# A change to a kernel

A Trainium2 kernel in raw Bass. Each change is traced through the code before it is run; then its result is given, and at the end why.

## The inputs

From the reference program:

~~~python
kernel_name = 'mk_gnn_ffn_d1_gnn_r64_75e456'
~~~

The reference program's inputs, by name, type and shape:

~~~text
x: float32 [10000, 1024]
src: int32 [5000]
dst: int32 [5000]
L0_gnn_rms_w: float32 [1024]
L0_gnn_W_down: float32 [1024, 256]
L0_gnn_Wl: float32 [256, 256]
L0_gnn_Wr: float32 [256, 256]
L0_gnn_att: float32 [4, 64]
L0_gnn_W_up: float32 [256, 1024]
L0_ffn_expert_tokens: float32 [8, 1024]
L0_ffn_W1: float32 [8, 1024, 64]
L0_ffn_b1: float32 [8, 64]
L0_ffn_W2: float32 [8, 64, 64]
L0_ffn_b2: float32 [8, 64]
L0_ffn_W3: float32 [8, 64, 1024]
L0_ffn_b3: float32 [8, 1024]
~~~

## The kernel

This version passes the check below. Parts that the changes do not touch are left out, as marked.

~~~python
from contextlib import ExitStack
import concourse.bass as bass
from concourse import mybir
N, D = 10000, 1024
E = 5000
HID, H = 256, 4
HD = HID // H
NE, EH = 8, 64
P, J = 125, 4
G = P * J
NG = N // G
KD = D // 128
KH = HID // 128
# ... lines 14 to 19 stand in the diff
LN_EPS, RMS_EPS = 1e-5, 1e-6
SLOPE = 0.2
TABLE = N + E // 2
CPG = NC // NG
MAPW = 100
HV = HID + H
# ... lines 26 to 30 left out
def wait(engine, sem, value):
    if isinstance(value, int) and value <= 0:
        return
    engine.wait_ge(sem, value)
def build(nc, x, src, dst, rms_w, w_down, wl, wr, att, w_up, tok, w1, b1, w2, b2, w3, b3, out):
    ctx = ExitStack()
    with ctx:
# ... lines 38 to 41 left out
        def run_of(at, *items):
            made = []
            for name, shape, dt in items:
                made.append(put(name, shape, dt, at))
                size = 2 if dt == BF16 else 4
                for n in shape[1:]:
                    size *= n
                at += (size + 31) // 32 * 32
            return (*made, at)
        def sem(name):
            return ctx.enter_context(nc.semaphore(name))
        psum = ctx.enter_context(nc.psum_tensor("psum", [128, 8 * HALF], F32))
        bank = [psum[:, HALF * i:HALF * (i + 1)] for i in range(8)]
        table = nc.dram_tensor("node_table", [TABLE, 2 * HID], F32)
# ... lines 56 to 67 left out
        (att_bc, stat, mv, var, rstd, nbias, tok_st, b3_hl, expand, at1) = run_of(
            at0,
            ("att_bc", [P, HID], F32), ("stat", [P, J, 12], F32), ("mv", [P, 2, J, 2], F32),
            ("var", [P, 2, J], F32), ("rstd", [P, 2, J], F32), ("nbias", [P, 2, J], F32),
            ("tok_st", [128, KD, 128], F32R), ("b3_hl", [2 * NE, D], F32R), ("expand", [NE, NE * EH], F32R))
        wup_hi, wup_lo, w1_hi, w1_lo, at2 = run_of(
# ... lines 74 to 78 left out
        w2_hi, w2_lo, w3_hi, w3_lo, at3 = run_of(
# ... lines 80 to 83 left out
        (ax, axn, axt_hi, axt_lo, ht_hi, ht_lo, trow, wd_hi, wd_lo, wlr_hi, wlr_lo, a_end) = run_of(
# ... lines 85 to 88 left out
            ("trow", [P, 2, J * 2 * HID], F32),
            ("wd_hi", [128, KD, HID], F32R), ("wd_lo", [128, KD, HID], F32R),
            ("wlr_hi", [128, KH, 2 * HID], F32R), ("wlr_lo", [128, KH, 2 * HID], F32R))
        wd_raw = put("wd_raw", [128, KD, HID], F32, a_end - 2 * KH * 2 * HID * 4 - KD * HID * 4)
        wlr_raw = put("wlr_raw", [128, KH, 2 * HID], F32, a_end - KH * 2 * HID * 4)
        (idx_rows, idx_f, tok_rows, b3_raw, b3_hi, b3_lo, expand_raw, own_rows, _) = run_of(
            at1,
            ("idx_rows", [NC, 3, P + 1], I32), ("idx_f", [NC, 3, P + 1], F32), ("tok_rows", [NE, D], F32),
            ("b3_raw", [2 * NE, D], F32), ("b3_hi", [2 * NE, D], F32R), ("b3_lo", [2 * NE, D], F32),
            ("expand_raw", [NE, NE * EH], F32), ("own_rows", [MAPW, N // MAPW], I32))
# ... lines 99 to 108 stand in the diff
            ("rden", [P, CB, H], F32), ("psr", [P, 2, CB, H], F32), ("lsb", [NC, HV], F32), ("carry", [NC, HV], F32))
        (cx1, cxn, cxt_hi, cxt_lo, gl, h_hi, h_lo, agg, aggt_hi, aggt_lo, sc_t, w_t, score, beats, beats2, rank,
         wdup, c_end) = run_of(
            at3,
            ("cx1", [P, J, D], F32), ("cxn", [P, J, D], F32),
            ("cxt_hi", [128, 2, G], F32R), ("cxt_lo", [128, 2, G], F32R), ("gl", [128, MF, G], F32),
            ("h_hi", [128, MF, G], F32R), ("h_lo", [128, MF, G], F32R), ("agg", [P, J, HID], F32),
# ... lines 116 to 122 left out
        assert origin + max(a_end, b_end, c_end, at3) <= nc.sbuf_usable_end, (a_end, b_end, c_end)
        consts = sem("consts")
        raw_idx, raw_small, raw_wa, raw_wlr, raw_wc = (
            sem("raw_idx"), sem("raw_small"), sem("raw_wa"), sem("raw_wlr"), sem("raw_wc"))
        raw_dst_row, raw_w3 = sem("raw_dst_row"), sem("raw_w3")
        setup_v, setup_t, setup_s, setup_p = sem("setup_v"), sem("setup_t"), sem("setup_s"), sem("setup_p")
        first_loaded = [sem(f"first_loaded{j}") for j in range(J)]
        ax_loaded = [sem("ax_loaded0"), sem("ax_loaded1")]
        a_bn, a_aggr, a_var, a_rstd, a_nb = sem("a_bn"), sem("a_aggr"), sem("a_var"), sem("a_rstd"), sem("a_nb")
        a_xn, a_tp, a_hi, a_lo, a_mm = sem("a_xn"), sem("a_tp"), sem("a_hi"), sem("a_lo"), sem("a_mm")
# ... lines 133 to 146 stand in the diff
        rows_stored = [sem("rows_stored0"), sem("rows_stored1")]
        cx_loaded = [[sem(f"cx_loaded{par}_{j}") for j in range(J)] for par in range(2)]
        out_stored = [[sem(f"out_stored{par}_{j}") for j in range(J)] for par in range(2)]
        agg_loaded = sem("agg_loaded")
        c_tp, c_mm, c_atp, c_up, c_rs, c_w2, c_wtp, c_wx, c_w3 = (
            sem("c_tp"), sem("c_mm"), sem("c_atp"), sem("c_up"), sem("c_rs"), sem("c_w2"), sem("c_wtp"),
            sem("c_wx"), sem("c_w3"))
        c_hi, c_ahi, c_g1, c_h1hi, c_g2, c_h2hi, c_xn = (
            sem("c_hi"), sem("c_ahi"), sem("c_g1"), sem("c_h1hi"), sem("c_g2"), sem("c_h2hi"), sem("c_xn"))
        c_lo, c_alo, c_sc, c_h1lo, c_upv, c_w3v, c_rt, c_w, c_wt, c_wmul, c_h2lo = (
            sem("c_lo"), sem("c_alo"), sem("c_sc"), sem("c_h1lo"), sem("c_upv"), sem("c_w3v"), sem("c_rt"),
            sem("c_w"), sem("c_wt"), sem("c_wmul"), sem("c_h2lo"))
        c_h1lo_p = sem("c_h1lo_p")
        c_bn, c_aggr, c_var, c_rstd, c_nb = sem("c_bn"), sem("c_aggr"), sem("c_var"), sem("c_rstd"), sem("c_nb")
        turns, turns_p = sem("turns"), sem("turns_p")
        w3_split_s, w3_split_v = sem("w3_split_s"), sem("w3_split_v")
        x_g = x.rearrange("(g p j) d -> g p (j d)", p=P, j=J)
        out_g = out.rearrange("(g p j) d -> g p (j d)", p=P, j=J)
        t_g = table[0:N, :].rearrange("(g p j) d -> g p (j d)", p=P, j=J)
        t_half = table[:, :].rearrange("n (a d) -> (n a) d", a=2)
        t_edge = t_half[2 * N:2 * N + E, :].rearrange("(c p) d -> p c d", p=P)
        T_A, H_A, X_A = bank[0:4], bank[4:6], bank[6:8]
        ACC, T_C, Y = bank[0:4], bank[4:6], bank[6:8]
        UP_BANK = [Y[1]] * 5 + [Y[0], Y[1], Y[0]]
        DOWN_BANK = [ACC[0], ACC[1], Y[1], Y[0], ACC[2], ACC[3], Y[0], Y[1]]
# ... lines 172 to 179 stand in the diff
                body(par, par)
            with engine.Fori(1, last // 2 - 1) as i:
                for par in range(2):
                    body(2 * i + par, par)
            for par in range(2):
                body(last - 2 + par, par)
# ... lines 186 to 190 left out
        def _(sp):
            def load_x(g, par):
                wait(sp, a_xn, J * (g - 1))
                sp.dma_start(ax[0:SPLIT, par, :], x_g[g, 0:SPLIT, :]).then_inc(ax_loaded[par], 16)
                sp.dma_start(ax[SPLIT:P, par, :], x_g[g, SPLIT:P, :]).then_inc(ax_loaded[par], 16)
            for j in range(J):
                for rows in (slice(0, SPLIT), slice(SPLIT, P)):
                    sp.dma_start(ax[rows, 0, D * j:D * (j + 1)], x_g[0, rows, D * j:D * (j + 1)]
                                 ).then_inc(first_loaded[j], 16)
            sp.dma_start(wd_raw[:, :, :], w_down.rearrange("(k p) n -> p k n", p=128)).then_inc(raw_wa, 16)
            sp.dma_start(rmsw[:, :], rms_w.rearrange("(k p) -> p k", p=128),
                         allow_slow_non_contiguous=True).then_inc(raw_wa, 16)
            load_x(1, 1)
            sp.dma_start(wlr_raw[:, :, 0:HID], wl.rearrange("(k p) n -> p k n", p=128)).then_inc(raw_wlr, 16)
            sp.dma_start(wlr_raw[:, :, HID:], wr.rearrange("(k p) n -> p k n", p=128)).then_inc(raw_wlr, 16)
# ... lines 206 to 211 left out
            sp.dma_start(idx_rows[0:NC - 1, 2, 0:P],
                         dst[1:1 + (NC - 1) * P].rearrange("(c p) -> c p", p=P)).then_inc(raw_idx, 16)
            sp.dma_start(idx_rows[NC - 1:NC, 2, 0:P - 1],
                         dst[1 + (NC - 1) * P:E].rearrange("(c p) -> c p", c=1)).then_inc(raw_idx, 16)
# ... lines 216 to 218 left out
            sp.dma_start(att_bc[:, :], att.rearrange("h d -> (h d)").partition_broadcast(P)).then_inc(raw_small, 16)
# ... lines 220 to 223 left out
            def body(g, par):
                if has(g, 2):
                    load_x(g + 2, par)
            pairs(sp, body)
            sp.wait_ge(map_put, 16 * (1 + NC))
            sp.dma_start(from_idx[:, :, :],
                         where_from[0:N, :].rearrange("(g p j) a -> p g (j a)", p=P, j=J)).then_inc(map_loaded, 16)
# ... lines 231 to 233 left out
            for k in range(KD):
                sp.dma_start(w1_raw[:, k, :].rearrange("p (e h) -> p e h", e=NE),
                             w1[:, 128 * k:128 * (k + 1), :].rearrange("e p h -> p e h")).then_inc(raw_wc, 16)
            for par in range(2):
                sp.wait_ge(t_stored[par], 32 * (NG // 2))
# ... lines 239 to 248 stand in the diff
            sp.wait_ge(b_scan, 2)
            for q in range(2):
                sp.dma_start(max_t[:, q, :],
                             max_row[2 * q:2 * q + 2, :].rearrange("h (c p) -> h c p", p=P)).then_inc(b_rows, 16)
            def load_cx(g, par, j):
                for rows in (slice(0, SPLIT), slice(SPLIT, P)):
                    sp.dma_start(cx[par][rows, j, :], x_g[g, rows, D * j:D * (j + 1)]
                                 ).then_inc(cx_loaded[par][j], 16)
            sp.wait_ge(b_lsb, 2)
            sp.dma_start(xls[P:P + 1, :, :], carry[:, :]).then_inc(carry_put, 16)
            for j in range(J):
                load_cx(0, 0, j)
            def store_rows(b, par):
                sp.wait_ge(b_out, b + 1)
                sp.dma_start(t_edge[:, bass.ds(CB * b, CB), :], orow[:, par, :, :]).then_inc(rows_stored[par], 16)
            with sp.Fori(0, NB // 2) as i:
                for par in range(2):
                    store_rows(2 * i + par, par)
            for par in range(2):
                sp.wait_ge(rows_stored[par], 16 * (NB // 2))
# ... lines 269 to 294 left out
        def _(pool):
            pool.memset(idx_rows[:, :, :], -1)
            pool.memset(tok_st[:, :, :].bitcast(F32), 0.0)
            pool.memset(ident[:, :], 0.0).then_inc(consts, 1)
# ... lines 299 to 308 left out
            pool.iota(scat_idx[:, 0:1], [[0, 1]], base=N, channel_multiplier=1).then_inc(setup_p, 1)
# ... lines 310 to 321 left out
            pool.dma_start(where_from[0:N, :].rearrange("(p i) a -> p (i a)", p=MAPW), own_rows[:, :]
# ... lines 323 to 326 left out
            def body(g, par):
                if has(g, 2):
                    rstd_a(g + 2, par)
                if isinstance(g, int) and g == 0:
                    pool.wait_ge(setup_v, 9)
                pool.wait_ge(map_put, 16 * (CPG * g + 1))
                pool.sem_inc(turns_p, 1)
                pool.tensor_copy(idx_now[:, 0:CPG], scat_idx[:, bass.ds(CPG * g, CPG)])
                pool.tensor_copy(row_now[:, :], row_of_edge[:, bass.ds(CPG * g, CPG)]).then_inc(map_copied, 1)
                pool.wait_ge(map_copied, g + 1)
                pool.sem_inc(turns_p, 1)
                for q in range(CPG):
                    pool.wait_ge(map_put, 16 * (CPG * g + q + 1))
                    pool.sem_inc(turns_p, 1)
                    pool.indirect_dma_start(
                        out=where_from[:, :], out_offset=bass.IndirectOffsetOnAxis(ap=idx_now[:, q:q + 1], axis=0),
                        in_=row_now[:, q:q + 1], in_offset=None).then_inc(map_put, 16)
            rstd_a(0, 0)
            rstd_a(1, 1)
            pairs(pool, body)
# ... lines 347 to 368 stand in the diff
                pool.tensor_tensor(lo[:, :, :], raw[:, :, :], hi[:, :, :].bitcast(F32), ALU.subtract
                                   ).then_inc(w1_split_p, 1)
            for b in range(NB):
                pool.wait_ge(b_scaled, b + 1)
                rows = xld[:, CB * b:CB * (b + 1), :].rearrange("p c (h d) -> p c h d", h=H)
                pool.tensor_tensor(rows, rows,
                                   psr[:, b % 2, :, :].unsqueeze(3)
                                   .broadcast_to([P, CB, H, HD]), ALU.mult).then_inc(b_self, 1)
            pool.wait_ge(b_out, NB)
            pool.memset(w2_raw[:, :, :], 0.0).then_inc(consts, 1)
            def gather_rows(g):
                pool.tensor_copy(idx_now[:, :], from_idx[:, bass.ds(g, 1), :].rearrange("p g j -> p (g j)")
# ... lines 381 to 383 left out
                for j in range(J):
                    pool.indirect_dma_start(
                        out=agg[:, j, :], out_offset=None, in_=t_half,
                        in_offset=bass.IndirectOffsetOnAxis(ap=idx_now[:, j:j + 1], axis=0)
# ... lines 388 to 392 left out
            for par in range(2):
                pool.wait_ge(rows_stored[par], 16 * (NB // 2))
# ... lines 395 to 404 left out
                    pool.wait_ge(c_h1hi, MF * g + m + 1)
                    pool.tensor_tensor(h_lo[:, m, :], gl[:, m, :], h_hi[:, m, :].bitcast(F32),
                                       ALU.subtract).then_inc(c_h1lo_p, 1)
                if has(g, 1):
                    rstd_c(g + 1, 1 - par)
# ... lines 410 to 422 stand in the diff
                act.activation(axn[:, par, j, :], ax[:, par, D * j:D * (j + 1)], ACT.Identity,
                               bias=nbias[:, par, j:j + 1], scale=rstd[:, par, j:j + 1]).then_inc(a_xn, 1)
            def high(g, k):
                t = KD * g + k
                act.wait_ge(a_tp, t + 1)
                wait(act, a_mm, t - 3)
                act.activation(axt_hi[:, k % 4, :], T_A[k % 4][:, 0:G], ACT.Copy).then_inc(a_hi, 1)
            def body(g, par):
                norms = {5: (0,), 6: (1,), 7: (2, 3)} if isinstance(g, int) and g == 0 else {j + 2: (j,) for j in range(J)}
                for k in range(2, KD):
                    high(g, k)
                    for j in norms.get(k, ()):
                        if has(g, 1):
                            norm(g + 1, 1 - par, j)
                    if k == 5 and has(g, -2):
                        store_table(g - 2, par)
                for m in range(KH):
                    act.wait_ge(a_mm, KD * (g + 1))
                    wait(act, a_lr, J * (g - 1))
                    act.activation(ht_hi[:, par, m, :], H_A[m][:, 0:G], ACT.Copy).then_inc(a_hhi, 1)
                if has(g, -1):
                    empty_lr(g - 1, 1 - par, 0)
                if has(g, 1):
                    high(g + 1, 0)
                    high(g + 1, 1)
                if has(g, -1):
                    empty_lr(g - 1, 1 - par, 2)
            def empty_lr(g, par, j):
                act.wait_ge(a_lr, J * g + j + 1)
                wait(act, t_stored[par], 16 * (g - par))
                act.activation(trow[:, par, 2 * HID * j:2 * HID * (j + 1)], X_A[0][0:P, :],
                               ACT.Copy).then_inc(a_ev_s, 1)
            def store_table(g, par):
                act.wait_ge(a_ev_s, 2 * (g + 1))
                act.wait_ge(a_ev_v, 2 * (g + 1))
                act.dma_start(t_g[g, 0:SPLIT, :], trow[0:SPLIT, par, :]).then_inc(t_stored[par], 16)
                act.dma_start(t_g[g, SPLIT:P, :], trow[SPLIT:P, par, :]).then_inc(t_stored[par], 16)
            for j in range(J):
# ... lines 461 to 467 stand in the diff
            empty_lr(NG - 1, 1, 2)
            store_table(NG - 1, 1)
# ... lines 470 to 488 stand in the diff
                act.wait_ge(c_atp, KH * g + m + 1)
                wait(act, c_up, 8 * g)
                act.activation(aggt_hi[:, m, :], T_C[m][:, 0:G], ACT.Copy).then_inc(c_ahi, 1)
            def norm_c(g, par):
                for j in range(J):
                    act.wait_ge(c_nb, g + 1)
                    wait(act, c_tp, KD * g)
                    act.activation(cxn[:, j, :], cx[par][:, j, :], ACT.Identity,
                                   bias=nbias[:, par, j:j + 1], scale=rstd[:, par, j:j + 1]).then_inc(c_xn, 1)
            def high_x(g, k):
                t = KD * g + k
                act.wait_ge(c_tp, t + 1)
                wait(act, c_mm, t - 1)
                act.activation(cxt_hi[:, k % 2, :], T_C[k % 2][:, 0:G], ACT.Copy).then_inc(c_hi, 1)
            def gelu1(g, m):
                act.wait_ge(c_mm, KD * (g + 1))
                wait(act, c_h2lo, W2P * (g - 1) + m + 2)
                act.activation(gl[:, m, :], ACC[m][:, 0:G], ACT.Gelu, bias=b1c[:, m:m + 1]).then_inc(c_g1, 1)
                act.wait_ge(c_g1, MF * g + m + 1)
                wait(act, c_w3, 8 * g)
                act.activation(h_hi[:, m, :], gl[:, m, :], ACT.Copy).then_inc(c_h1hi, 1)
# ... lines 510 to 512 left out
            def high2(g, step):
                m, rows = WEIGHTING[step]
                act.wait_ge(c_wmul, W2P * g + step + 1)
                act.activation(h_hi[:, m, rows], gl[:, m, rows], ACT.Copy).then_inc(c_h2hi, 1)
            def body_c(g, par):
                for k in range(2, KD):
                    high_x(g, k)
                    if isinstance(g, int) and g == 0:
                        if k == 2:
                            act.wait_ge(raw_w3, 16 * 3)
                            act.activation(w2_hi[:, :, :], w2_raw[:, :, :], ACT.Copy).then_inc(w3_split_s, 1)
# ... lines 524 to 548 left out
        def _(dve):
# ... lines 550 to 553 left out
            def moments(g, par, bn_sem, aggr_sem, var_sem, scale, shift):
                dve.wait_ge(bn_sem, 8 * (g + 1))
                dve.sem_inc(turns, 1)
                for j in range(J):
                    last = dve.bn_aggr(mv[:, par, j, :], stat[:, j, :])
                last.then_inc(aggr_sem, 1)
                dve.wait_ge(aggr_sem, g + 1)
                dve.tensor_scalar(var[:, par, :], mv[:, par, :, 1], scale, shift, ALU.mult, ALU.add
                                  ).then_inc(var_sem, 1)
            def bias_of(g, par, rstd_sem, nb_sem):
                dve.wait_ge(rstd_sem, g + 1)
                dve.scalar_tensor_tensor(nbias[:, par, :], mv[:, par, :, 0], -1.0, rstd[:, par, :],
                                         ALU.mult, ALU.mult).then_inc(nb_sem, 1)
            def moments_a(g, par):
                moments(g, par, a_bn, a_aggr, a_var, 1.0 + RMS_EPS, LN_EPS * RMS_EPS)
            def bn_a(g, par, piece):
# ... lines 570 to 572 left out
                elif piece == 0:
                    dve.wait_ge(ax_loaded[par], 16 * (g + par))
                    wait(dve, a_aggr, g)
                bn(g, par, piece, ax[:, par, D * (piece // 2):D * (piece // 2 + 1)], a_bn)
            for piece in range(8):
                bn_a(0, 0, piece)
            moments_a(0, 0)
            bias_of(0, 0, a_rstd, a_nb)
            def low(g, k):
# ... lines 582 to 594 stand in the diff
                dve.wait_ge(setup_t, 1)
                dve.tensor_scalar(src_idx[:, :], X_A[0][0:P, 0:NC], 2.0, None, ALU.mult)
                dve.tensor_copy(dst_idx[:, :], X_A[0][0:P, NC:2 * NC])
                dve.tensor_copy(dst_col[:, :], X_A[0][0:P + 1, NC:2 * NC])
                dve.tensor_copy(dst_next_col[:, :], X_A[0][0:P, 2 * NC:3 * NC]).then_inc(setup_v, 1)
# ... lines 600 to 605 left out
                dve.tensor_scalar(fresh_c[:, :], fresh_c[:, :], FAR, None, ALU.mult)
                dve.tensor_tensor(dst_next_col[:, :], dst_next_col[:, :], dst_col[0:P, :],
                                  ALU.is_equal).then_inc(setup_v, 1)
                dve.tensor_scalar(eq_last[:, :], dst_col[0:P, :], -1.0, trash[:, 0:1], ALU.mult, ALU.add
                                  ).then_inc(setup_v, 1)
                dve.wait_ge(setup_v, 7)
                dve.tensor_tensor(dst_next_col[:, :], dst_next_col[:, :], eq_last[:, :],
                                  ALU.mult).then_inc(setup_v, 1)
                dve.wait_ge(setup_v, 8)
                dve.tensor_tensor(scat_idx[:, :], dst_col[0:P, :], dst_next_col[:, :], ALU.add
                                  ).then_inc(setup_v, 1)
            def experts_setup():
# ... lines 618 to 623 left out
                dve.tensor_scalar(dup_rest[:, :], dup_mask[:, :], -1.0, 1.0, ALU.mult, ALU.add)
# ... lines 625 to 630 left out
                dve.tensor_scalar(b3_lo[:, :], b3_lo[:, :], dup_rest[:, 0:1], None, ALU.mult).then_inc(b_split_v, 1)
                dve.wait_ge(b_split_v, 2)
                dve.scalar_tensor_tensor(b3_hl[:, :], b3_hi[:, :].bitcast(F32), dup_mask[:, 0:1], b3_lo[:, :],
                                         ALU.mult, ALU.add).then_inc(setup_v, 1)
            def empty_lr(g, par, j):
                dve.wait_ge(a_lr, J * g + j + 1)
                wait(dve, t_stored[par], 16 * (g - par))
                dve.tensor_copy(trow[:, par, 2 * HID * j:2 * HID * (j + 1)], X_A[1][0:P, :]).then_inc(a_ev_v, 1)
            def body(g, par):
                at_start = isinstance(g, int) and g == 0
                for k in range(2, KD):
                    low(g, k)
                    if at_start:
                        if k == 2:
                            for piece in range(8):
                                bn_a(1, 1, piece)
                            moments_a(1, 1)
# ... lines 648 to 654 stand in the diff
                            for piece in range(3 * (k - 5), min(3 * (k - 4), 8)):
                                bn_a(2, 0, piece)
                    elif has(g, 2):
                        bn_a(g + 2, par, k - 2)
                        if k >= 6:
                            bn_a(g + 2, par, k)
                for m in range(KH):
                    dve.wait_ge(a_hhi, KH * g + m + 1)
                    dve.tensor_tensor(ht_lo[:, par, m, :], H_A[m][:, 0:G],
                                      ht_hi[:, par, m, :].bitcast(F32), ALU.subtract).then_inc(a_hlo, 1)
                if has(g, 1):
                    low(g + 1, 0)
                if has(g, -1):
                    empty_lr(g - 1, 1 - par, 1)
                if has(g, 2):
                    moments_a(g + 2, par)
                if has(g, 1):
                    low(g + 1, 1)
                if has(g, 2):
                    bias_of(g + 2, par, a_rstd, a_nb)
                if has(g, -1):
                    empty_lr(g - 1, 1 - par, 3)
                if at_start:
                    dve.wait_ge(raw_small, 16 * 6)
                    indices_setup()
                    experts_setup()
            pairs(dve, body)
# ... lines 682 to 720 stand in the diff
                dve.wait_ge(b_max_t, q + 1)
                dve.tensor_copy(max_t[:, q, :], bank[q][0:2 * NC, 0:P]).then_inc(b_max, 1)
            dve.wait_ge(raw_dst_row, 16)
            dve.tensor_tensor(eq_last[:, :], dst_col[0:P, :], dst_row[0:P, P - 1:E:P], ALU.is_equal
                              ).then_inc(b_mask, 1)
            dve.scalar_tensor_tensor(earlier[:, 1:NC], dst_row[0:NC, P - 1:E - P:P], last_of_chunk[:, 0:1],
                                     earlier[:, 1:NC], ALU.is_equal, ALU.mult).then_inc(b_mask, 1)
            dve.wait_ge(b_zsel, 1)
            dve.wait_ge(b_mask, 1)
            dve.tensor_copy(zmat[:, :, :].rearrange("p a b -> p (a b)")[:, 0:NC * NC:NC + 1], eq_last[:, :]
                            ).then_inc(b_mask, 1)
            dve.wait_ge(b_fresh, 16 * H + 1)
            dve.wait_ge(b_rows, 32)
            dve.tensor_tensor_scan(max_row[:, :], fresh[:, 0:E], max_row[:, :], FAR, ALU.add, ALU.max
                                   ).then_inc(b_scan, 1)
            dve.wait_ge(b_scan, 1)
            dve.tensor_tensor_scan(max_row[:, ::-1], fresh[:, E:0:-1], max_row[:, ::-1], FAR, ALU.add, ALU.max
                                   ).then_inc(b_scan, 1)
            for kind in range(2):
                dve.wait_ge(b_back, 2)
                dve.tensor_tensor(pe_pair[:, kind, :, :], pe_pair[:, kind, :, :],
                                  bank[2][0:P, 0:H * NC].rearrange("p (h c) -> p h c", h=H),
                                  ALU.subtract).then_inc(b_max, 1)
            dve.wait_ge(b_max, 5)
            dve.tensor_copy(tot[:, :, :], pe_pair[:, 0, :, 0:CB]).then_inc(b_max, 1)
            dve.wait_ge(b_exp, 1)
            dve.tensor_copy(xls[0:P, :, HID:HV], pexp[:, 0, :, :].rearrange("p h c -> p c h"))
            def weigh(b, par):
                rows = xls[0:P, bass.ds(CB * b, CB), 0:HID].rearrange("p c (h d) -> p c h d", h=H)
                dve.tensor_tensor(rows, rows,
                                  pexp[:, 0, :, bass.ds(CB * b, CB)].rearrange("p h c -> p c h").unsqueeze(3)
                                  .broadcast_to([P, CB, H, HD]), ALU.mult).then_inc(b_v, 1)
# ... lines 753 to 755 left out
            def same_segment(b, par):
                wait(dve, b_num, b - 1)
# ... lines 758 to 764 left out
            dve.tensor_copy(lsb[:, :], bank[3][0:NC, 0:HV]).then_inc(b_lsb, 1)
            dve.wait_ge(b_l, 2)
            dve.tensor_copy(carry[:, :], bank[4][0:NC, 0:HV]).then_inc(b_lsb, 1)
            def finish(b, par):
# ... lines 769 to 776 left out
                wait(dve, b_self, b - 1)
                dve.tensor_tensor(psr[:, par, :, :], own, rden[:, :, :], ALU.mult).then_inc(b_scaled, 1)
                wait(dve, rows_stored[par], 8 * (b - par))
                dve.tensor_tensor(
                    orow[:, par, :, :].rearrange("p q (h d) -> p q h d", h=H),
                    sums[:, :, 0:HID].rearrange("p q (h d) -> p q h d", h=H),
                    rden[:, :, :].unsqueeze(3).broadcast_to([P, CB, H, HD]), ALU.mult).then_inc(b_den, 1)
            def add_own(b, par):
                dve.wait_ge(b_den, 3 * b + 3)
                dve.wait_ge(b_self, b + 1)
                dve.tensor_tensor(orow[:, par, :, :], orow[:, par, :, :], xld[:, bass.ds(CB * b, CB), :],
                                  ALU.add).then_inc(b_out, 1)
# ... lines 789 to 808 left out
            def residual(g, par, u, y):
# ... lines 810 to 814 left out
                dve.tensor_tensor(piece, piece, y[0:P, :], ALU.add).then_inc(c_upv, 1)
            def bn_c(g, par, u):
                if u == 0:
                    wait(dve, c_aggr, g)
# ... lines 819 to 826 left out
            def low2(g, step):
                m, rows = WEIGHTING[step]
# ... lines 829 to 831 left out
            def weight(g, step):
                m, rows = WEIGHTING[step]
# ... lines 834 to 837 left out
            def route(g):
# ... lines 839 to 842 left out
                dve.tensor_tensor(score[:, :, :], score[:, :, :], parts[:, :, NE:2 * NE], ALU.add).then_inc(c_rt, 1)
# ... lines 844 to 856 left out
                dve.tensor_reduce(rank[:, :, :], beats[:, :, :, :], AX.X, ALU.add).then_inc(c_w, 1)
# ... lines 858 to 861 left out
            def weights_t(g):
                dve.wait_ge(c_wtp, g + 1)
                wait(dve, c_w3, 8 * g)
                dve.tensor_copy(w_t[:, :], T_C[1][0:2 * NE, 0:G]).then_inc(c_wt, 1)
            def result(g, par, u):
# ... lines 867 to 869 left out
                dve.tensor_tensor(piece, piece, DOWN_BANK[u][0:P, :], ALU.add).then_inc(c_w3v, 1)
            def body_c(g, par):
# ... lines 872 to 894 left out
                wait(dve, c_rs, g)
# ... lines 896 to 943 left out
        def _(pe):
# ... lines 945 to 948 left out
            def small_setup():
                pe.wait_ge(setup_v, 3)
                for n in range(3):
                    last = pe.transpose(X_A[0][0:P + 1, NC * n:NC * (n + 1)], idx_f[:, n, :], ident[0:NC, 0:NC])
                last.then_inc(setup_t, 1)
                pe.wait_ge(raw_small, 16 * 6)
                for k in range(KD):
                    last = pe.transpose(X_A[1][:, NE * k:NE * (k + 1)], tok_rows[:, 128 * k:128 * (k + 1)],
                                        ident[0:NE, 0:NE])
                last.then_inc(setup_t, 1)
            def turn(g, par, k):
                t = KD * g + k
                wait(pe, a_lo, t - 3)
                if k == 0:
                    pe.wait_ge(a_xn, J * (g + 1))
                for j in range(J):
                    last = pe.transpose(T_A[k % 4][:, P * j:P * (j + 1)], axn[:, par, j, 128 * k:128 * (k + 1)],
                                        ident[0:P, 0:P])
                last.then_inc(a_tp, 1)
            def left_right(g, par, j):
# ... lines 969 to 972 left out
                wait(pe, a_ev_s if j % 2 == 0 else a_ev_v, 2 * g + j // 2)
                for m in range(KH):
                    rows = slice(P * j, P * (j + 1))
                    last = product(X_A[j % 2][0:P, :], (ht_hi[:, par, m, rows], ht_lo[:, par, m, rows]),
                                   (wlr_hi[:, m, :], wlr_lo[:, m, :]), m == 0, m == KH - 1)
                last.then_inc(a_lr, 1)
            def body(g, par):
                for k in range(KD):
                    if k + 2 < KD:
                        turn(g, par, k + 2)
                    pe.wait_ge(a_lo, KD * g + k + 1)
                    if k == 0:
                        wait(pe, a_hlo, KH * g)
                    for m in range(KH):
                        cols = slice(128 * m, 128 * (m + 1))
                        last = product(H_A[m][:, 0:G], (wd_hi[:, k, cols], wd_lo[:, k, cols]),
                                       (axt_hi[:, k % 4, :], axt_lo[:, k % 4, :]), k == 0, k == KD - 1)
                    last.then_inc(a_mm, 1)
                for j in range(J):
                    if has(g, -1):
                        left_right(g - 1, 1 - par, j)
                    if j < 2 and has(g, 1):
                        turn(g + 1, 1 - par, j)
                if isinstance(g, int) and g == 0:
                    small_setup()
            pe.wait_ge(consts, 2)
            turn(0, 0, 0)
            turn(0, 0, 1)
            pe.wait_ge(setup_v, 1)
# ... lines 1002 to 1022 stand in the diff
                             ident[0:P, 0:P]).then_inc(b_max_t, 1)
            pe.wait_ge(b_rows, 64)
            for q in range(2):
                pe.transpose(bank[2][0:P, 2 * NC * q:2 * NC * (q + 1)], max_t[:, q, :],
                             ident[0:2 * NC, 0:2 * NC]).then_inc(b_back, 1)
            pe.wait_ge(b_mask, 3)
            for c in range(NC):
                pe.wait_ge(b_v, c // CB + 1)
                last = pe.matmul(bank[3][0:NC, 0:HV], zmat[:, c, :], xls[0:P, c, :], start=c == 0,
                                 stop=c == NC - 1, skip_group_check=True)
            last.then_inc(b_l, 1)
            pe.wait_ge(b_lsb, 1)
            pe.matmul(bank[4][0:NC, 0:HV], earlier[:, :], lsb[:, :], start=True, stop=True,
                      skip_group_check=True).then_inc(b_l, 1)
            def segment_sums(b, par):
                pe.wait_ge(b_sb, b + 1)
                wait(pe, b_out, b - 1)
                for q in range(CB):
                    last = pe.matmul(bank[4 * par + q][0:P, 0:HV], smat[:, par, q, :],
                                     xls[:, bass.ds(CB * b + q, 1), :].rearrange("p c d -> p (c d)"),
                                     start=True, stop=True, skip_group_check=True)
                last.then_inc(b_num, 1)
# ... lines 1045 to 1050 left out
            def turn_c(g, k):
# ... lines 1052 to 1054 left out
                else:
                    wait(pe, c_wmul, W2P * g - 1 + k)
# ... lines 1057 to 1060 left out
                for j in range(J):
                    last = pe.transpose(T_C[k % 2][:, P * j:P * (j + 1)], cxn[:, j, 128 * k:128 * (k + 1)],
                                        ident[0:P, 0:P])
                last.then_inc(c_tp, 1)
            def turn_agg(g, m):
                if m == 0:
                    pe.wait_ge(agg_loaded, 16 * J * (g + 1))
                wait(pe, c_wmul, W2P * (g - 1) - 1 + m)
                for j in range(J):
                    last = pe.transpose(T_C[m][:, P * j:P * (j + 1)], agg[:, j, 128 * m:128 * (m + 1)],
                                        ident[0:P, 0:P])
                last.then_inc(c_atp, 1)
            def up(g, u, y):
                j, n = u // 2, u % 2
                for m in range(KH):
                    rows, cols = slice(P * j, P * (j + 1)), slice(HALF * n, HALF * (n + 1))
                    last = product(y[0:P, :], (aggt_hi[:, m, rows], aggt_lo[:, m, rows]),
                                   (wup_hi[:, m, cols], wup_lo[:, m, cols]), m == 0, m == KH - 1)
                last.then_inc(c_up, 1)
            def next_up(g, u):
                if u == 0:
                    pe.wait_ge(c_alo, KH * (g + 1))
                    wait(pe, c_w3v, 8 * (g - 1))
# ... lines 1084 to 1088 left out
            def hidden1(g, k):
                pe.wait_ge(c_lo, KD * g + k + 1)
                if k == 0:
                    wait(pe, c_w3v, 8 * g - 2)
# ... lines 1093 to 1096 left out
                if k == 0:
                    wait(pe, c_w3v, 8 * g - 1)
                pe.matmul(Y[0][:, 0:G], tok_st[:, k, :], cxt_hi[:, k % 2, :], start=k == 0, stop=False,
                          skip_group_check=True)
                pe.matmul(Y[0][:, 0:G], tok_st[:, k, :], cxt_lo[:, k % 2, :], start=False, stop=k == KD - 1,
                          skip_group_check=True).then_inc(c_mm, 1)
            def score_rows(g):
                pe.wait_ge(c_sc, g + 1)
                for j in range(J):
                    last = pe.transpose(T_C[0][0:P, 128 * j:128 * (j + 1)], sc_t[:, P * j:P * (j + 1)],
                                        ident[:, :])
                last.then_inc(c_rs, 1)
# ... lines 1109 to 1117 left out
            def weights_rows(g):
                pe.wait_ge(c_w, 3 * (g + 1))
                for j in range(J):
                    last = pe.transpose(T_C[1][0:2 * NE, P * j:P * (j + 1)],
                                        wdup[:, j, :, :].rearrange("p a e -> p (a e)"), ident[0:P, 0:P])
                last.then_inc(c_wtp, 1)
            def spread(g, m):
# ... lines 1125 to 1128 left out
                pe.matmul(T_C[m % 2][:, 0:G], expand[:, 128 * m:128 * (m + 1)], w_t[0:NE, :], start=True,
                          stop=True, skip_group_check=True).then_inc(c_wx, 1)
# ... lines 1131 to 1141 left out
            def down_part(g, u, m):
                j, n = u // 2, u % 2
                rows, cols = slice(P * j, P * (j + 1)), slice(HALF * n, HALF * (n + 1))
                last = product(DOWN_BANK[u][0:P, :], (h_hi[:, m, rows], h_lo[:, m, rows]),
                               (w3_hi[:, m, cols], w3_lo[:, m, cols]), False, m == MF - 1)
                if m == MF - 1:
                    last.then_inc(c_w3, 1)
# ... lines 1149 to 1194 left out
            for u in range(8):
                wait(pe, c_upv, u - 1)
# ... lines 1197 to 1218 left out
~~~

## The check

Each version is built for the chip and then run in the instruction-level simulator with its race detector on. The run must end, and the outputs must be finite and agree with the reference within bounds. A version can fail by a data race, a semaphore race, a deadlock, NaN or inf, wrong values, a read of memory that it has not written, or a refusal by the build. The simulator fills memory that was never written with NaN and refuses most reads of bytes that still belong to an earlier tile.

## Change 1, to the kernel above

~~~diff
--- before.py
+++ after.py
@@ -14,6 +14,9 @@
 MF = NE * EH // 128
 HALF = 512
 NC = E // P
+CG = 2
+NBG = NC // CG
+TD = 4
 CB = 4
 NB = NC // CB
 SPLIT = 112
@@ -99,10 +102,9 @@
         xls, xld, dst_row, at4 = run_of(
             at2, ("xls", [P + 1, NC, HV], F32), ("xld", [P, NC, HID], F32), ("dst_row", [P + 1, E], I32))
         td, msg, at5 = run_of(
-            at4, ("td", [P, 2, CB, 2 * HID], F32), ("msg", [P, 2, 2 * CB, HID], F32))
-        fresh, b_end = run_of(at5, ("fresh", [H, E + 8], BF16))
-        max_row, max_t, zmat, _ = run_of(
-            at4, ("max_row", [H, E], F32), ("max_t", [NC * 2, 2, P], F32), ("zmat", [P, NC, NC], F32))
+            at4, ("td", [P, TD, CG, 2 * HID], F32), ("msg", [P, 2, 2, CG, HID], F32))
+        fresh, zmat, b_end = run_of(at5, ("fresh", [H, E + 8], BF16), ("zmat", [P, NC, NC], F32))
+        max_row, max_t, _ = run_of(at4, ("max_row", [H, E], F32), ("max_t", [NC * 2, 2, P], F32))
         (smat, orow, tot, rden, psr, lsb, carry, _) = run_of(
             at4,
             ("smat", [P + 1, 2, CB, P], F32), ("orow", [P, 2, CB, HID], F32), ("tot", [P, CB, H], F32),
@@ -133,14 +135,15 @@
         a_hhi, a_hlo, a_lr = sem("a_hhi"), sem("a_hlo"), sem("a_lr")
         a_ev_s, a_ev_v = sem("a_ev_s"), sem("a_ev_v")
         t_stored = [sem("t_stored0"), sem("t_stored1")]
-        gathered = [sem("gathered0"), sem("gathered1")]
+        gathered = [sem(f"gathered{t}") for t in range(TD)]
         b_split_s, b_split_v, b_fresh = sem("b_split_s"), sem("b_split_v"), sem("b_fresh")
-        b_add, b_xld, b_leak, b_mul, b_red = sem("b_add"), sem("b_xld"), sem("b_leak"), sem("b_mul"), sem("b_red")
+        b_xld, b_leak, b_mul, b_red = sem("b_xld"), sem("b_leak"), sem("b_mul"), sem("b_red")
         b_max, b_max_t, b_rows, b_scan, b_back, b_exp = (
             sem("b_max"), sem("b_max_t"), sem("b_rows"), sem("b_scan"), sem("b_back"), sem("b_exp"))
         b_zsel, b_v, b_z, b_l, b_lsb = sem("b_zsel"), sem("b_v"), sem("b_z"), sem("b_l"), sem("b_lsb")
         b_sb, b_num, b_den, b_self, b_out = sem("b_sb"), sem("b_num"), sem("b_den"), sem("b_self"), sem("b_out")
         b_scaled = sem("b_scaled")
+        wd_split = sem("wd_split")
         b_sum, b_slope = sem("b_sum"), sem("b_slope")
         b_mask, carry_put, w1_split_p = sem("b_mask"), sem("carry_put"), sem("w1_split_p")
         map_copied, map_put, map_loaded = sem("map_copied"), sem("map_put"), sem("map_loaded")
@@ -172,8 +175,18 @@
         W2P = MF + 1
         KU = 4
         WEIGHTING = [(0, slice(0, G // 2)), (0, slice(G // 2, G))] + [(m, slice(0, G)) for m in range(1, MF)]
-        def own_sums(par):
-            return psum[0:P, CB * HID * par:CB * HID * (par + 1)].rearrange("p (c d) -> p c d", c=CB)
+        def messages(par):
+            return psum[0:P, 2 * CG * HID * par:2 * CG * HID * (par + 1)].rearrange(
+                "p (k c d) -> p k c d", k=2, c=CG)
+        def batches_of_gathers(engine, body):
+            for t in range(TD):
+                body(t, t)
+            with engine.Fori(1, NBG // TD) as i:
+                for t in range(TD):
+                    body(TD * i + t, t)
+        FILL = 2 * CG * 16
+        def wait_gathered(engine, b, t):
+            wait(engine, gathered[t], FILL // TD * (b - t) + FILL)
         block = ctx.enter_context(nc.Block())
         def pairs(engine, body, last=NG):
             for par in range(2):
@@ -239,10 +252,10 @@
             for h in range(H):
                 sp.dma_start(fresh[h:h + 1, 0:E].rearrange("h (c p) -> h c p", p=P), fresh_c[:, :]
                              ).then_inc(b_fresh, 16)
-            sp.wait_ge(b_add, NB - 4)
+            sp.wait_ge(b_sum, NBG - 8)
             sp.dma_start(dst_row[:, :], dst.partition_broadcast(P + 1)).then_inc(raw_dst_row, 16)
             sp.wait_ge(b_max, 3)
-            sp.wait_ge(b_xld, NB)
+            sp.wait_ge(b_xld, NBG)
             for q in range(2):
                 sp.dma_start(max_row[2 * q:2 * q + 2, :].rearrange("h (c p) -> h c p", p=P),
                              max_t[:, q, :]).then_inc(b_rows, 16)
@@ -347,22 +360,21 @@
             for par in range(2):
                 pool.wait_ge(t_stored[par], 32 * (NG // 2))
             pool.wait_ge(setup_v, 9)
-            for b in range(NB):
-                if b >= 2:
-                    pool.wait_ge(b_add, b - 1)
-                    pool.wait_ge(b_xld, b - 1)
-                    pool.wait_ge(b_sum, b - 1)
-                for q in range(CB):
-                    c = CB * b + q
+            for b in range(NBG):
+                t = b % TD
+                if b >= TD:
+                    pool.wait_ge(b_xld, b - TD + 1)
+                    pool.wait_ge(b_sum, b - TD + 1)
+                for q in range(CG):
+                    c = CG * b + q
                     pool.indirect_dma_start(
                         out=xls[0:P, c, 0:HID], out_offset=None, in_=t_half[0:2 * N, :],
                         in_offset=bass.IndirectOffsetOnAxis(ap=src_idx[:, c:c + 1], axis=0)
-                    ).then_inc(gathered[b % 2], 16)
+                    ).then_inc(gathered[t], 16)
                     pool.indirect_dma_start(
-                        out=td[:, b % 2, q, :], out_offset=None, in_=table[0:N, :],
+                        out=td[:, t, q, :], out_offset=None, in_=table[0:N, :],
                         in_offset=bass.IndirectOffsetOnAxis(ap=dst_idx[:, c:c + 1], axis=0)
-                    ).then_inc(gathered[b % 2], 16)
-            pool.wait_ge(b_red, 2 * NB)
+                    ).then_inc(gathered[t], 16)
             pool.memset(zmat[:, :, :], 0.0).then_inc(b_zsel, 1)
             for n, (lo, raw, hi) in enumerate(((wup_lo, wup_raw, wup_hi), (w1_lo, w1_raw, w1_hi))):
                 pool.wait_ge(b_split_s, n + 1)
@@ -410,13 +422,6 @@
             pairs(pool, body_c)
         @block.scalar
         def _(act):
-            def split_weights():
-                act.wait_ge(raw_wa, 16 * 2)
-                for k in range(KD):
-                    last = act.activation(wd_hi[:, k, :], wd_raw[:, k, :], ACT.Copy, scale=rmsw[:, k:k + 1])
-                last.then_inc(setup_s, 1)
-                act.wait_ge(raw_wlr, 16 * 2)
-                act.activation(wlr_hi[:, :, :], wlr_raw[:, :, :], ACT.Copy).then_inc(setup_s, 1)
             def norm(g, par, j):
                 act.wait_ge(a_nb, g + 1)
                 wait(act, a_tp, KD * (g - 1))
@@ -461,7 +466,8 @@
                 norm(0, 0, j)
             high(0, 0)
             high(0, 1)
-            split_weights()
+            act.wait_ge(raw_wlr, 16 * 2)
+            act.activation(wlr_hi[:, :, :], wlr_raw[:, :, :], ACT.Copy).then_inc(setup_s, 1)
             pairs(act, body)
             store_table(NG - 2, 0)
             empty_lr(NG - 1, 1, 0)
@@ -470,19 +476,13 @@
             act.wait_ge(raw_wc, 16 * (1 + KD))
             act.activation(wup_hi[:, :, :], wup_raw[:, :, :], ACT.Copy).then_inc(b_split_s, 1)
             act.activation(w1_hi[:, :, :], w1_raw[:, :, :], ACT.Copy).then_inc(b_split_s, 1)
-            def body_b(b, par):
-                fills = 2 * CB * 16
-                act.wait_ge(gathered[par], fills // 2 * (b - par) + fills)
-                act.activation(xld[:, bass.ds(CB * b, CB), :], td[:, par, :, 0:HID], ACT.Copy).then_inc(b_xld, 1)
+            def body_b(b, t):
+                wait_gathered(act, b, t)
+                act.activation(xld[:, bass.ds(CG * b, CG), :], td[:, t, :, 0:HID], ACT.Copy).then_inc(b_xld, 1)
                 act.wait_ge(b_sum, b + 1)
                 wait(act, b_red, 2 * (b - 1))
-                act.activation(msg[:, par, CB:2 * CB, :], own_sums(par), ACT.Copy, scale=SLOPE
-                               ).then_inc(b_slope, 1)
-            body_b(0, 0)
-            body_b(1, 1)
-            with act.Fori(1, NB // 2) as i:
-                for par in range(2):
-                    body_b(2 * i + par, par)
+                act.activation(msg[:, t % 2, :, :, :], messages(t % 2), ACT.Copy, scale=SLOPE).then_inc(b_slope, 1)
+            batches_of_gathers(act, body_b)
             act.wait_ge(b_max, 6)
             act.activation(pexp[:, :, :, :], pe_pair[:, :, :, :], ACT.Exp).then_inc(b_exp, 1)
             def split_agg(m, g):
@@ -582,13 +582,17 @@
                 dve.wait_ge(a_hi, KD * g + k + 1)
                 dve.tensor_tensor(axt_lo[:, k % 4, :], T_A[k % 4][:, 0:G], axt_hi[:, k % 4, :].bitcast(F32),
                                   ALU.subtract).then_inc(a_lo, 1)
-            low(0, 0)
-            low(0, 1)
-            dve.wait_ge(setup_s, 1)
+            dve.wait_ge(raw_wa, 16 * 2)
             for k in range(KD):
+                dve.tensor_scalar(wd_hi[:, k, :], wd_raw[:, k, :], rmsw[:, k:k + 1], None, ALU.mult
+                                  ).then_inc(wd_split, 1)
+            for k in range(KD):
+                dve.wait_ge(wd_split, k + 1)
                 last = dve.scalar_tensor_tensor(wd_lo[:, k, :], wd_raw[:, k, :], rmsw[:, k:k + 1],
                                                 wd_hi[:, k, :].bitcast(F32), ALU.mult, ALU.subtract)
             last.then_inc(setup_v, 1)
+            low(0, 0)
+            low(0, 1)
             def indices_setup():
                 dve.wait_ge(raw_idx, 16 * 5)
                 dve.tensor_copy(idx_f[:, :, :], idx_rows[:, :, :]).then_inc(setup_v, 1)
@@ -648,7 +652,7 @@
                         elif k == 3:
                             bias_of(1, 1, a_rstd, a_nb)
                         elif k == 4:
-                            dve.wait_ge(setup_s, 2)
+                            dve.wait_ge(setup_s, 1)
                             dve.tensor_tensor(wlr_lo[:, :, :], wlr_raw[:, :, :], wlr_hi[:, :, :].bitcast(F32),
                                               ALU.subtract).then_inc(setup_v, 1)
                         else:
@@ -682,39 +686,23 @@
             empty_lr(NG - 1, 1, 1)
             empty_lr(NG - 1, 1, 3)
             dve.memset(fresh[:, E:E + 8], 0.0).then_inc(b_fresh, 1)
-            def add_messages(b, par):
-                fills = 2 * CB * 16
-                dve.wait_ge(gathered[par], fills // 2 * (b - par) + fills)
-                wait(dve, b_red, 2 * (b - 1))
-                dve.tensor_tensor(msg[:, par, 0:CB, :], xls[0:P, bass.ds(CB * b, CB), 0:HID],
-                                  td[:, par, :, HID:2 * HID], ALU.add).then_inc(b_add, 1)
-            def sum_scores(b, par):
-                dve.wait_ge(b_add, b + 1)
-                dve.scalar_tensor_tensor(msg[:, par, 0:CB, :], msg[:, par, 0:CB, :], SLOPE, msg[:, par, 0:CB, :],
-                                         ALU.mult, ALU.max).then_inc(b_leak, 1)
+            def sum_scores(b, t):
+                par = t % 2
                 dve.wait_ge(b_slope, b + 1)
-                dve.tensor_tensor(msg[:, par, CB:2 * CB, :], own_sums(par), msg[:, par, CB:2 * CB, :], ALU.max
+                dve.tensor_tensor(msg[:, par, :, :, :], messages(par), msg[:, par, :, :, :], ALU.max
                                   ).then_inc(b_leak, 1)
-                dve.wait_ge(b_leak, 2 * b + 2)
-                dve.tensor_tensor(msg[:, par, :, :], msg[:, par, :, :],
-                                  att_bc[:, :].unsqueeze(1).broadcast_to([P, 2 * CB, HID]),
+                dve.wait_ge(b_leak, b + 1)
+                rows = msg[:, par, :, :, :].rearrange("p k c d -> p (k c) d")
+                dve.tensor_tensor(rows, rows, att_bc[:, :].unsqueeze(1).broadcast_to([P, 2 * CG, HID]),
                                   ALU.mult).then_inc(b_mul, 1)
                 dve.wait_ge(b_mul, b + 1)
                 for kind in range(2):
                     dve.tensor_reduce(
-                        pe_pair[:, kind, :, bass.ds(CB * b, CB)].rearrange("p h c -> p c h"),
-                        msg[:, par, CB * kind:CB * (kind + 1), :].rearrange("p c (h d) -> p c h d", h=H),
+                        pe_pair[:, kind, :, bass.ds(CG * b, CG)].rearrange("p h c -> p c h"),
+                        msg[:, par, kind, :, :].rearrange("p c (h d) -> p c h d", h=H),
                         AX.X, ALU.add).then_inc(b_red, 1)
-            add_messages(0, 0)
-            add_messages(1, 1)
-            sum_scores(0, 0)
-            with dve.Fori(1, NB // 2) as i:
-                add_messages(2 * i, 0)
-                sum_scores(2 * i - 1, 1)
-                add_messages(2 * i + 1, 1)
-                sum_scores(2 * i, 0)
-            sum_scores(NB - 1, 1)
-            dve.wait_ge(b_red, 2 * NB)
+            batches_of_gathers(dve, sum_scores)
+            dve.wait_ge(b_red, 2 * NBG)
             dve.tensor_tensor(pexp[:, 0, :, :], pe_pair[:, 0, :, :], pe_pair[:, 1, :, :], ALU.max
                               ).then_inc(b_max, 1)
             for q in range(2):
@@ -1002,21 +990,16 @@
             pairs(pe, body)
             for j in range(J):
                 left_right(NG - 1, 1, j)
-            def own_messages(b, par):
-                fills = 2 * CB * 16
-                pe.wait_ge(gathered[par], fills // 2 * (b - par) + fills)
-                wait(pe, b_leak, 2 * (b - 1))
-                for q in range(0, CB, 2):
-                    for side in range(2):
-                        last = pe.matmul(bank[2 * par + q // 2][0:P, :], ident[0:P, 0:P],
-                                         td[:, par, q:q + 2, HID * side:HID * (side + 1)],
-                                         start=side == 0, stop=side == 1, skip_group_check=True)
+            def add_rows(b, t):
+                wait_gathered(pe, b, t)
+                wait(pe, b_leak, b - 1)
+                ahead = (xls[0:P, bass.ds(CG * b, CG), 0:HID], td[:, t, :, 0:HID])
+                for kind in range(2):
+                    for n, rows in enumerate((ahead[kind], td[:, t, :, HID:2 * HID])):
+                        last = pe.matmul(bank[2 * (t % 2) + kind][0:P, :], ident[0:P, 0:P], rows,
+                                         start=n == 0, stop=n == 1, skip_group_check=True)
                 last.then_inc(b_sum, 1)
-            own_messages(0, 0)
-            own_messages(1, 1)
-            with pe.Fori(1, NB // 2) as i:
-                for par in range(2):
-                    own_messages(2 * i + par, par)
+            batches_of_gathers(pe, add_rows)
             pe.wait_ge(b_max, 1)
             for q in range(2):
                 pe.transpose(bank[q][0:2 * NC, 0:P], pexp[:, 0, 2 * q:2 * q + 2, :].rearrange("p h c -> p (h c)"),
~~~

### Trace

1. Hunks in order.
- Constants: CG=2, NBG=40/2=20, TD=4.
- Memory: `td` [P,4,2,512], `msg` [P,2,2,2,256]; `zmat` moves from the `at4` overlay to behind `fresh`, inside `b_end`.
- Semaphores: four `gathered`, `b_add` gone, `wd_split` new.
- Helpers: `messages`, `batches_of_gathers`, `wait_gathered`.
- SP: waits on `b_sum` 12 and `b_xld` 20.
- Pool: 20 gather batches in four slots; `b_red` wait before the `zmat` memset removed.
- ACT: `split_weights` removed, `wlr_hi` kept; `body_b` scales both kinds from PSUM.
- DVE: `wd_hi` split moves here, before `low(0, 0)`; `setup_s` 2 becomes 1; `add_messages` dropped, one max over both kinds.
- PE: `add_rows` uses banks 0-3 for both kinds.

2. Gather counts. FILL=2·2·16=64. Batch 0: 64. Batch 4, slot 0: 16·4+64=128. Batch 19, slot 3: 16·16+64=320, which is five fills. Slot t is refilled only after `b_xld` ≥ b-3 and `b_sum` ≥ b-3, and both of those consumers first wait for the full earlier fill. So no increment of fill n+1 can satisfy a wait for fill n. Loop: static 0..3, then `Fori(1, 5)` gives 4..19. All 20 are covered.

3. `td` reuse. Readers are ACT (left half, to `xld`) and PE (both halves). For b=4, `b_xld` ≥ 1 and `b_sum` ≥ 1 say batch 0 is read. DVE no longer reads `td`, so dropping `b_add` loses nothing.

4. PSUM. Batch b writes banks 2(b%2) and 2(b%2)+1 with 512 columns each. The moving operand [125,2,256] is 512 fp32, exactly one bank. PE waits `b_leak` ≥ b-1: at b=2 that is 1, and DVE's batch 0 max increments it after its `b_slope` wait, so ACT's read is over too. ACT and DVE on the same bank are separated by `b_slope` b+1. Each kind owns its bank and starts with `start=n == 0`. Kind 0 adds xls + dst-right, kind 1 adds dst-left + dst-right, the same sums as the old pair.

5. `msg`. ACT writes slot b%2 after `b_red` ≥ 2(b-1): at b=2 that is 2, both reductions of batch 0. DVE's multiply waits `b_leak` b+1 and the reductions wait `b_mul` b+1. max(v, 0.2v) is the leaky form. `rearrange("p k c d -> p (k c) d")` merges adjacent strides. This path closes.

6. Does the removed `b_red` wait expose `zmat`? The new address lies past `td`, `msg` and `fresh`, so batches still in progress never touch it. `max_row` and `max_t` still overlie `td`/`msg`; SP stores there after `b_max` 3 and `b_xld` 20, and DVE's first `b_max` comes after `b_red` 40. Ordered.

7. Weights. DVE waits `raw_wa` 32, writes eight `wd_hi` slices, each with its increment, and reads slice k after `wd_split` k+1. `wd_raw` sits at `a_end` - 16384 - 8192... its position must be worked out: 2·KH·2·HID·4 = 8192 and KD·HID·4 = 8192, so it begins at `a_end` - 16384. Both `wlr` arrays take 8192, hence `wd_raw` is exactly `wd_lo`. The low split is in place, element by element, each slice after its high is formed. One queue increments `wd_split`, in order. `setup_s` now has one increment, matching the wait for 1. PE's first two `turn`s need no `low`, and of the other engines' work DVE's moved weight split needs only the loads before `low(0, 0)`. No cycle.

8. Space. Is the 6400-byte growth small against the limit? The assert is `origin + max(a_end, b_end, c_end, at3) <= nc.sbuf_usable_end`. Bytes per partition:
- `at0` to `at1`: 1024+192+64+32+32+32+4096+4096+2048 = 11616.
- `at1` to `at2`: shapes are left out, but the uses fix sizes: `wup_hi[:, m, cols]` with KH=2 and 1024 columns is 8192, and w1 with KD=8 and 512 columns is 16384. With a low twin each, at 4 bytes: 49152. The start at `at1` and the low dtype are inferred.
- `xls` 40·260·4 = 41600, `xld` 40960, `dst_row` 20000: 102560.
- `td` 4·2·512·4 = 16384, `msg` 8·256·4 = 16384: 32768.
- `fresh` 5008·2 = 10016.
Old `b_end` = `at0` + 206112. New: plus 40·40·4 = 6400, giving `at0` + 212512.

9. The limit. The Trainium skill's SBUF page gives 224 KiB active per partition on trn2 less 16 KiB of DMA descriptor scratch, about 208 KiB = 212992 bytes. That leaves 480 bytes for `origin` plus `at0`. What lies below `at0` is left out, yet `ident` is sliced 128×128 in fp32 (512 bytes) and lives throughout; `pe_pair` and `pexp` are [P,2,4,40] fp32, 1280 bytes each, and live beside `xls`, `xld`, `td`, `msg`. `src_idx`, `dst_idx`, `dst_col`, `scat_idx` add 160 each. So `at0` is probably at least 3 KB, and the sum is some 216 KB, over by roughly 3 KB or more. The old layout had up to 6880 bytes for these and fitted.

10. Could something reverse it? Bf16 low weights would free 24576 bytes, but `wd_lo`, `wlr_lo`, `cxt_lo`, `h_lo` are all F32R and the products pair the weights with F32R operands, so that is unlikely. A usable end above 208 KiB would also reverse it; the skill page supports none.

11. `a_end` and `c_end`: the A buffers total about 138 KB, and the visible C list is well below B. B is the binding region. The old `zmat` was an overlay discarded into `_`; the new one counts in `b_end`.

12. Weighing. Semaphore counts, slot reuse, bank sharing and the in-place split all close. The remaining fault is the `zmat` placement, which makes `b_end` exceed the usable partition, met at the assert before any instruction runs. It rests on inferred sizes below `at2` and on the 208 KiB end. The forecast is a refused build.

Verdict before the run: the build refuses it (chance of passing: 35 in 100).

### Result

The version passed the check.

## Why change 1 passed

A near version failed with a data race:

~~~text
RaceCondition: Single-core race (core 0)
WRITE(zmat_123) without proper synchronization with prior op WRITE(fresh_120) that updates b_fresh to 17, but this WRITE only waited on b_fresh >= 0. The prior op is SDMA packets on HWDGE queue of SP (qSPDynamicHW) engines 0,1,2,3,4,5,6,7,8,9 (#71 on engine 0).
Prior Instruction I-240 :  SP DMACopy wait:S[t_stored1]>=320 out=[dt.bfloat16@fresh_120_set:[[5008, 1], [125, 40], [1, 125]]] in=[dt.bfloat16@fresh_c_71_set:[[125, 40], [1, 1], [1, 125]]] queue=qSPDynamicHW mode=Copy oob_is_err=True cce_op=AluOpType.bypass single_packet=False ant_dge_precooked=False  update:S[b_fresh]+=16
[cut]
~~~

From that version to this one:

~~~diff
--- before.py
+++ after.py
@@ -104,7 +104,6 @@
         td, msg, at5 = run_of(
             at4, ("td", [P, TD, CG, 2 * HID], F32), ("msg", [P, 2, 2, CG, HID], F32))
-        fresh, b_end = run_of(at5, ("fresh", [H, E + 8], BF16))
-        max_row, max_t, zmat, _ = run_of(
-            at4, ("max_row", [H, E], F32), ("max_t", [NC * 2, 2, P], F32), ("zmat", [P, NC, NC], F32))
+        fresh, zmat, b_end = run_of(at5, ("fresh", [H, E + 8], BF16), ("zmat", [P, NC, NC], F32))
+        max_row, max_t, _ = run_of(at4, ("max_row", [H, E], F32), ("max_t", [NC * 2, 2, P], F32))
         (smat, orow, tot, rden, psr, lsb, carry, _) = run_of(
             at4,
@@ -377,5 +376,4 @@
                         in_offset=bass.IndirectOffsetOnAxis(ap=dst_idx[:, c:c + 1], axis=0)
                     ).then_inc(gathered[t], 16)
-            pool.wait_ge(b_red, 2 * NBG)
             pool.memset(zmat[:, :, :], 0.0).then_inc(b_zsel, 1)
             for n, (lo, raw, hi) in enumerate(((wup_lo, wup_raw, wup_hi), (w1_lo, w1_raw, w1_hi))):
~~~

The easiest place to break was the address of `zmat`. `td` keeps 16384 bytes per partition, but the new `msg`, `[P, 2, 2, CG, HID]`, takes 2·2·2·256·4 = 8192, half of before. So `at5`, where `fresh` begins, moves from `at4` + 32768 to `at4` + 24576.

In the near version `zmat` still followed `max_row` (20000) and `max_t` (1024 padded). It filled `at4` + 21024 to 27424, whose last 2848 bytes lie on `fresh`. The message names that pair: a write of `zmat`, whose first writer in the code is Pool's memset, against SP's copy from `fresh_c`, with no wait on `b_fresh`. Its `pool.wait_ge(b_red, 2 * NBG)` covered the score readers, not `fresh`. A wait alone would not repair it: DVE writes the `zmat` diagonal before the scans read `fresh`.

The protecting line is `fresh, zmat, b_end = run_of(at5, ...)`. `zmat` now starts at `at4` + 34592, after the 10016 bytes of `fresh` and past `td` and `msg`, so the `b_red` wait can go. In the kernel before, the larger `msg` kept `zmat` below `fresh`. `max_row` and `max_t` still overlie `td` and `msg`; `b_max` 3 and `b_xld` 20 order SP's stores there. The rule is the code's layout arithmetic, with the message confirming the overlap.

On a chip. No chip run of this version is shown, and a pass in the simulator leaves that open.

The trace in hindsight. Step 8 went wrong: "`msg` 8·256·4 = 16384". The product is 8192. With `td` the pair takes 24576, so new `b_end` is `at0` + 204320 on the trace's own inferred weights, 1792 bytes below the old 206112. The move of `zmat` adds 6400, but `msg` gives back 8192. Multiplying the printed shape would have shown a region that shrinks, so the assert that passed before could not newly fail through `b_end`.

Steps 9 and 12 inherit the error. The "480 bytes" left should be 8672, and the estimate of some 216 KB, over the limit, falls. Step 10 has a slip of its own: the low weights take 24576 bytes in fp32, so bf16 would free half of that, 12288, not 24576. Step 8's opening "6400-byte growth" counted only one of the two changes.

Step 6 was right that the new address clears `td`, `msg` and `fresh`, but it never asked where the old overlay would lie once `msg` halved, so it missed why the move was needed. Steps 2 to 5 and 7 hold on recount.

To carry over. When a change resizes a buffer in a chain of `run_of` offsets, multiply out every new shape and recompute each later start, then check every overlay that begins at an earlier offset against the buffers that moved down.
